# A change to a kernel

A Trainium2 kernel in raw Bass. Each change is traced through the code before it is run; then its result is given, and at the end why.

## The inputs

From the reference program:

~~~python
kernel_name = 'mk_flamingo_gated_d1_seqx_r4_e6f380'
~~~

The reference program's inputs, by name, type and shape:

~~~text
x: float32 [8, 512, 256]
ctx_1024: float32 [8, 512, 256]
g_xattn: float32 [1]
g_ffn: float32 [1]
L0_xattn_igate_w: float32 [8, 768]
L0_xattn_igate_b: float32 [8]
L0_xattn_fgate_w: float32 [8, 768]
L0_xattn_fgate_b: float32 [8]
L0_xattn_ln_scale: float32 [256]
L0_ffn_w1: float32 [8, 704, 256]
L0_ffn_w2: float32 [8, 256, 704]
L0_ffn_w3: float32 [8, 704, 256]
L0_ffn_new_w1: float32 [1, 704, 256]
L0_ffn_new_w2: float32 [1, 256, 704]
L0_ffn_new_w3: float32 [1, 704, 256]
L0_ffn_gate_weight: float32 [8, 256]
L0_ffn_new_gate_weight: float32 [1, 256]
L0_ffn_gate_bias: float32 [1]
~~~

## The kernel

This version passes the check below. Parts that the changes do not touch are left out, as marked.

~~~python
from contextlib import ExitStack
import concourse.bass as bass
from concourse import mybir
ALU = mybir.AluOpType
ACT = mybir.ActivationFunctionType
AX = mybir.AxisListType
F32 = mybir.dt.float32
BF16 = mybir.dt.bfloat16
I32 = mybir.dt.int32
U32 = mybir.dt.uint32
P = 128
NB, S, D, NH = 8, 512, 256, 8
DH = D // NH
DV = DH + 1
NC = S // P
NT = NB * NC
BH = NB * NH
TOK = NB * S
NE, HID, TOPK = 9, 704, 2
KD = D // P
HG = 4
NM = 6
HREM = HID - 5 * P
W13 = KD * 2 * HID
W2C = NM * D
WE = W13 + W2C
WALL = NE * WE
WCH = WALL // NT
SLOT = 256
FULL, HALF = 32, 8
GRP = FULL // HALF + 1
STEPS = FULL + HALF
NQ = 2 * FULL + HALF
W3 = 3
NAHEAD = 4
YW = D + 16
SKIP = 8192.0
LN_EPS, N_EPS, TOP_EPS = 1e-5, 1e-6, 1e-20
SCALE = float(1.0 / DH ** 0.5)
NEG = -1e30
def build(nc, x, kv, wgate, fib, lnrow, gsc, wroute, rbias, wts, out):
    with ExitStack() as ctx:
        def sb(name, shape, dt=F32):
            return ctx.enter_context(nc.sbuf_tensor(name, shape, dt))
        def sem(name):
            return ctx.enter_context(nc.semaphore(name))
        def dram(name, shape, dt):
            return nc.dram_tensor(name, shape, dt, kind="Internal").ap()
        e_d = dram("e_d", [BH, S], F32); dec_d = dram("dec_d", [BH, NC], F32)
        am_d = dram("am_d", [NB, 3 * NH, 2, S], BF16)
        w_d = dram("w_d", [P, 2, WALL], BF16)
        y_d = dram("y_d", [TOK, YW], F32)
        bank = ctx.enter_context(nc.psum_tensor("bank", [P, 8, 512], F32))
        rowj = sb("rowj", [P, P]); rowjb = sb("rowjb", [P, P], BF16); pairj = sb("pairj", [P, HALF]); pcol = sb("pcol", [P, 1]); blk = sb("blk", [P, HG * DV])
        tokp1 = sb("tokp1", [P, NT])
        identf = sb("identf", [P, P]); identb = sb("identb", [P, P], BF16)
        upperb = sb("upperb", [P, P], BF16); onesb = sb("onesb", [P, P], BF16)
        maskb = sb("maskb", [P, P], BF16); sel24 = sb("sel24", [24, NH], BF16)
        selt = sb("selt", [24, NH]); blkm = sb("blkm", [P, HG * DV]); blkt = sb("blkt", [P, HG * DV])
        eps_c = sb("eps_c", [P, 1]); one_c = sb("one_c", [P, 1])
        ones_row = sb("ones_row", [P, S])
        wg = sb("wg", [P, 6, 2 * NH]); wwin = sb("wwin", [P, 4, 3 * BH]); fib_s = sb("fib_s", [1, P])
        lnr = sb("lnr", [P, D]); gs = sb("gs", [P, 2]); tg = sb("tg", [P, 2]); lsg = sb("lsg", [P, D])
        wr = sb("wr", [P, KD, NE]); rb = sb("rb", [P, NE])
        col = sb("col", [P, NT, 2 * NH]); dec = sb("dec", [P, NB, 2, NC])
        h = sb("h", [P, NC, D])
        xc = [sb(f"xc{w}", [P, NC, D]) for w in range(2)]; st2 = sb("st2", [P, NC, 6]); st3 = sb("st3", [P, NC, 6])
        mv = sb("mv", [P, NC, 2, 2]); lv = sb("lv", [P, NC, 2]); rs = sb("rs", [P, NC, 2])
        x2 = sb("x2", [P, NC, D]); y = sb("y", [P, NC, D])
        yT = [sb(f"yT{w}", [P, KD, P]) for w in range(2)]; lg = sb("lg", [P, NT, NE])
        attn_ctx = ExitStack()
        def attn(name, shape, dt=F32):
            return attn_ctx.enter_context(nc.sbuf_tensor(name, shape, dt))
        qT = attn("qT", [P, NB, NC, D]); kT = attn("kT", [P, NB, NC, D])
        vb = [attn(f"vb{w}", [P, NC, NH * DV]) for w in range(2)]
        EB = [attn(f"EB{w}", [P, 2, S]) for w in range(2)]; qE = [attn(f"qE{w}", [P, D]) for w in range(2)]
        amb = [attn(f"amb{w}", [24, 2, S], BF16) for w in range(2)]
        Dm = [[attn(f"Dm{w}{g}", [P, 512]) for g in range(2)] for w in range(2)]
        Cm = [[attn(f"Cm{w}{g}", [P, 512]) for g in range(2)] for w in range(2)]
        kw = [attn(f"kw{w}", [P, D]) for w in range(2)]; St = [attn(f"St{w}", [P, 2, HG * DV]) for w in range(2)]
        Ut = attn("Ut", [P, 2, HG * DV])
        n1 = attn("n1", [P, NH]); n2 = attn("n2", [P, NH]); n3 = attn("n3", [P, NH])
        wst = [attn(f"wst{w}", [P, WCH]) for w in range(2)]
        whl = [attn(f"whl{w}", [P, 2, WCH], BF16) for w in range(2)]
        early_ctx = ExitStack()
        def early(name, shape, dt=F32):
            return early_ctx.enter_context(nc.sbuf_tensor(name, shape, dt))
        xa = [early(f"xa{n}", [P, NC, D]) for n in range(NB)]
        qn = [(x2, y)[u // NC][:, u % NC, :] for u in range(8)]
        stA = early("stA", [P, NT, 6]); mvA = early("mvA", [P, NT, 2]); lvA = early("lvA", [P, NT]); rsA = early("rsA", [P, NT])
        early_ctx.close()
        g1 = early("g1", [BH, S]); g2 = early("g2", [BH, S]); g3 = early("g3", [BH, S])
        lf = early("lf", [BH, S]); cs = early("cs", [BH, S]); ga = early("ga", [BH, S]); gm = early("gm", [BH, S])
        r1 = early("r1", [BH, S]); r2 = early("r2", [BH, S])
        ap = [early(f"ap{k}", [BH, S], BF16) for k in range(3)]
        mp = [early(f"mp{k}", [BH, S], BF16) for k in range(3)]
        gw = early("gw", [BH, S]); gE = early("gE", [BH, S]); gn = early("gn", [BH, S]); gd = early("gd", [BH, NC])
        gdx = early("gdx", [BH, NC])
        early_ctx.close()
        attn_ctx.close()
        s_iota = sem("s_iota"); s_const = sem("s_const"); s_small = sem("s_small"); s_tanh = sem("s_tanh")
        s_wz = sem("s_wz"); s_wwin = sem("s_wwin"); s_lsg = sem("s_lsg")
        a_x = [sem(f"a_x{n}") for n in range(NB)]; a_k = [sem(f"a_k{n}") for n in range(NB)]
        a_st = sem("a_st"); a_mv = sem("a_mv"); a_lv = sem("a_lv"); a_rs = sem("a_rs"); a_q = sem("a_q")
        a_tr = sem("a_tr"); a_qt = sem("a_qt"); a_gp = sem("a_gp")
        g_act = sem("g_act"); g_pl = sem("g_pl"); g_dve = sem("g_dve"); g_am = sem("g_am"); g_col = sem("g_col")
        g_dec = sem("g_dec"); g_e = sem("g_e"); s_dec = sem("s_dec"); g_cols = sem("g_cols")
        b_kv = [sem(f"b_kv{w}") for w in range(2)]
        b_am = [sem(f"b_am{w}") for w in range(2)]; b_e = [sem(f"b_e{w}") for w in range(2)]; b_qe = sem("b_qe")
        b_dl = sem("b_dl"); b_s = sem("b_s"); b_D = sem("b_D"); b_C = sem("b_C")
        b_kw = sem("b_kw"); b_ut = sem("b_ut"); b_st = sem("b_st")
        b_h = sem("b_h"); b_n = sem("b_n"); b_ho = sem("b_ho")
        w_in = [sem(f"w_in{w}") for w in range(2)]; w_hi = sem("w_hi"); w_lo = sem("w_lo")
        w_out = [sem(f"w_out{w}") for w in range(2)]
        c_x = [sem(f"c_x{w}") for w in range(2)]; c_st2 = sem("c_st2"); c_mv2 = sem("c_mv2"); c_st3 = sem("c_st3"); c_mv3 = sem("c_mv3")
        c_lv = sem("c_lv"); c_rs = sem("c_rs"); c_xa = sem("c_xa"); c_xn = sem("c_xn"); c_x2 = sem("c_x2"); c_y = sem("c_y"); c_yT = sem("c_yT"); c_yc = sem("c_yc")
        c_lp = sem("c_lp"); c_lg = sem("c_lg"); c_x2o = [sem(f"c_x2o{c}") for c in range(NC)]; c_yo = [sem(f"c_yo{c}") for c in range(NC)]
        s_pace = sem("s_pace")
        def fence(eng):
            eng.sem_inc(s_pace, 1)
        def ge(eng, sem, val):
            if isinstance(val, int):
                if val > 0:
                    eng.wait_ge(sem, val)
                return
            eng.wait_ge(sem, val)
            if eng.engine in (nc.sync.engine, nc.gpsimd.engine):
                fence(eng)
        x_v = x.rearrange("(t p) d -> p t d", p=P)
# ... lines 130 to 133 left out
        def consts_pool(pool):
            nc.gpsimd.iota(rowj[:, :], [[1, P]], base=0, channel_multiplier=0,
                           allow_small_or_imprecise_dtypes=True).then_inc(s_iota, 1)
            nc.gpsimd.iota(pcol[:, :], [[1, 1]], base=0, channel_multiplier=1,
                           allow_small_or_imprecise_dtypes=True).then_inc(s_iota, 1)
            nc.gpsimd.iota(blk[:, :].rearrange("p (h e) -> p h e", e=DV), [[DH, HG], [0, DV]], base=0,
                           channel_multiplier=0, allow_small_or_imprecise_dtypes=True).then_inc(s_iota, 1)
            nc.gpsimd.iota(tokp1[:, :], [[P, NT]], base=1, channel_multiplier=1,
                           allow_small_or_imprecise_dtypes=True).then_inc(s_iota, 1)
            nc.gpsimd.iota(pairj[:, :].rearrange("p (g j) -> p g j", j=2), [[1, HALF // 2], [0, 2]], base=FULL,
                           channel_multiplier=0, allow_small_or_imprecise_dtypes=True).then_inc(s_iota, 1)
            nc.gpsimd.memset(wwin[:, :, :], 0.0).then_inc(s_wz, 1)
        NCONST = 14
        def consts_dve(dve):
# ... lines 148 to 164 left out
        def wwin_dve(dve):
            dve.wait_ge(s_small, 16 * 6)
            dve.wait_ge(s_wz, 1)
            for n, i in enumerate((1, 0)):
                dst = wwin[:, :, BH * (n + 1):BH * (n + 1) + NH]
                gate = wg[:, :, i * NH:(i + 1) * NH]
                nc.vector.tensor_copy(dst[:, 0:2, :], gate[:, 0:2, :]).then_inc(s_wwin, 1)
                nc.vector.tensor_tensor(dst[:, 2:4, :], gate[:, 2:4, :], gate[:, 4:6, :], ALU.add).then_inc(s_wwin, 1)
        def lsg_dve(dve):
            dve.wait_ge(s_tanh, 1)
            nc.vector.tensor_scalar(lsg[:, :], lnr[:, :], tg[:, 0:1], None, ALU.mult).then_inc(s_lsg, 1)
        def consts_act(act):
            act.wait_ge(s_small, 16 * 6)
            nc.scalar.activation(tg[:, :], gs[:, :], ACT.Tanh).then_inc(s_tanh, 1)
        def a_x_sync(sp, n):
            sp.dma_start(xa[n][:, :, :], x_v[:, n * NC:(n + 1) * NC, :]).then_inc(a_x[n], 16)
        def a_k_sync(sp, n):
            sp.dma_start(kT[:, n, :, :], k_v[:, n * NC:(n + 1) * NC, 0:D]).then_inc(a_k[n], 16)
        def a_stats_dve(dve, n):
            ge(dve, a_x[n], 16)
            for c in range(NC):
                nc.vector.bn_stats(stA[:, n * NC + c, :], xa[n][:, c, :]).then_inc(a_st, 1)
            ge(dve, a_st, n * NC + NC)
            for c in range(NC):
                nc.vector.bn_aggr(mvA[:, n * NC + c, :], stA[:, n * NC + c, :]).then_inc(a_mv, 1)
        def a_qn_dve(dve, n):
            ge(dve, a_rs, n + 1)
            ge(dve, a_tr, n * 2 - 2)
            for c in range(NC):
                t = n * NC + c
                nc.vector.tensor_scalar(qn[(n % 2) * NC + c][:, :], xa[n][:, c, :], mvA[:, t, 0:1], rsA[:, t:t + 1],
                                        ALU.subtract, ALU.mult).then_inc(a_q, 1)
        def a_norm_act(act, n):
            ts = slice(n * NC, (n + 1) * NC)
            ge(act, a_mv, n * NC + NC)
            nc.scalar.activation(lvA[:, ts], mvA[:, ts, 1], ACT.Ln, bias=eps_c[:, 0:1]).then_inc(a_lv, 1)
            ge(act, a_lv, n + 1)
            nc.scalar.activation(rsA[:, ts], lvA[:, ts], ACT.Exp, scale=-0.5).then_inc(a_rs, 1)
        def a_qt_act(act, n):
            for v in range(2):
                ge(act, a_tr, n * 2 + (v + 1))
                nc.scalar.copy(qT[:, n, 2 * v:2 * v + 2, :].rearrange("p c d -> p (c d)"),
                               bank[:, 2 * (n % 2) + v, :]).then_inc(a_qt, 1)
        GATES = bank[:, 4, :]
        def a_pe_bias(pe):
            pe.wait_ge(s_small, 16 * 6)
            nc.tensor.matmul(GATES, fib_s[0:1, :], ones_row[0:1, :], start=True, stop=False)
        def a_pe_gates(pe, n):
            o = BH - n * NH
            ge(pe, a_k[n], 16)
            for k in range(KD):
                nc.tensor.matmul(GATES, wwin[:, KD + k, o:o + P], kT[:, n, :, k * P:(k + 1) * P], start=False, stop=False)
            ge(pe, a_qt, n * 2 + 2)
            for k in range(KD):
                mm = nc.tensor.matmul(GATES, wwin[:, k, o:o + P], qT[:, n, :, k * P:(k + 1) * P], start=False,
                                      stop=(n == NB - 1 and k == KD - 1))
            mm.then_inc(a_gp, 1)
        def a_pe_turn(pe, n):
            for v in range(2):
                ge(pe, a_q, n * NC + (2 * v + 2))
                ge(pe, a_qt, n * 2 + (v - 3))
                for j in range(2):
                    for k in range(KD):
                        mm = nc.tensor.transpose(bank[:, 2 * (n % 2) + v, (2 * j + k) * P:(2 * j + k + 1) * P],
                                                 qn[(n % 2) * NC + 2 * v + j][:, k * P:(k + 1) * P], identf[:, :])
                mm.then_inc(a_tr, 1)
        def ends(t):
            return t[:, :].rearrange("p (c s) -> p c s", c=NC)[:, :, P - 1:P]
        def g_actf_all(act):
            act.wait_ge(a_gp, NB)
            nc.scalar.activation(g1[:, :], GATES[0:BH, :], ACT.Abs).then_inc(g_act, 1)
            act.wait_ge(g_act, 1)
            nc.scalar.activation(g2[:, :], g1[:, :], ACT.Exp, scale=-1.0).then_inc(g_act, 1)
            act.wait_ge(g_act, 2)
            nc.scalar.activation(g3[:, :], g2[:, :], ACT.Ln, bias=one_c[0:BH, 0:1]).then_inc(g_act, 1)
            act.wait_ge(g_dve, 14)
            nc.scalar.activation(gw[:, :], g1[:, :], ACT.Exp).then_inc(g_act, 1)
            nc.scalar.activation(gn[:, :], g3[:, :], ACT.Exp, scale=-1.0).then_inc(g_act, 1)
            nc.scalar.activation(gdx[:, :], gd[:, :], ACT.Exp).then_inc(g_act, 1)
            nc.scalar.activation(gE[:, :], g2[:, :], ACT.Exp).then_inc(g_act, 1)
            act.wait_ge(g_col, 1)
            for k in range(2):
                src = bank[:, 2 + k, 0:NC * BH].rearrange("p (c b h) -> p b c h", c=NC, b=NB)
                dst = col[:, :, k * NH:(k + 1) * NH].rearrange("p (b c) h -> p b c h", b=NB)
                nc.scalar.copy(dst, src).then_inc(g_cols, 1)
        def g_pe_all(pe):
            pe.wait_ge(g_act, 5)
            for k, src in enumerate((gw, gn)):
                for c in range(NC):
                    mm = nc.tensor.transpose(bank[:, 2 + k, c * BH:(c + 1) * BH], src[:, c * P:(c + 1) * P],
                                             identf[0:BH, 0:BH])
            mm.then_inc(g_col, 1)
            b_s_pe(pe, 0)
            b_dl_pe(pe, 0)
            pe.wait_ge(g_cols, 2)
        def g_dvef(dve):
            V = nc.vector
            dve.wait_ge(g_act, 3)
            V.scalar_tensor_tensor(lf[:, :], GATES[0:BH, :], 0.0, g3[:, :], ALU.min, ALU.subtract).then_inc(g_dve, 1)
            dve.wait_ge(g_dve, 1)
            V.tensor_tensor_scan(cs[:, :], ones_row[0:BH, :], lf[:, :], 0.0, ALU.mult, ALU.add).then_inc(g_dve, 1)
            dve.wait_ge(g_dve, 2)
            V.tensor_tensor(ga[:, :], GATES[BH:2 * BH, :], cs[:, :], ALU.subtract).then_inc(g_dve, 1)
            dve.wait_ge(g_dve, 3)
            V.tensor_tensor_scan(gm[:, :], ga[:, :], ga[:, :], -3e38, ALU.max, ALU.max).then_inc(g_dve, 1)
# ... lines 270 to 274 left out
            dve.wait_ge(g_dve, 5)
            V.scalar_tensor_tensor(r2[:, :], gm[:, :], -1.0, mp[0][:, :], ALU.mult, ALU.subtract).then_inc(g_dve, 1)
            V.memset(gd[:, 0:1], 0.0).then_inc(g_dve, 1)
            dve.wait_ge(g_dve, 6)
            V.tensor_copy(mp[1][:, :], r2[:, :]).then_inc(g_dve, 1)
            V.tensor_tensor(gd[:, 1:NC], me[:, 0:NC - 1], me[:, 1:NC], ALU.subtract).then_inc(g_dve, 1)
            dve.wait_ge(g_dve, 8)
            V.tensor_tensor(mp[2][:, :], r2[:, :], mp[1][:, :], ALU.subtract).then_inc(g_dve, 1)
            V.tensor_tensor(c4(g1), c4(ga), m_end.to_broadcast([BH, NC, P]), ALU.subtract).then_inc(g_dve, 1)
            V.memset(g2[:, 0:P], 0.0).then_inc(g_dve, 1)
            V.tensor_tensor(c4(g2)[:, 1:NC, :], m_end[:, 0:NC - 1, :].to_broadcast([BH, NC - 1, P]), c4(gm)[:, 1:NC, :],
                            ALU.subtract).then_inc(g_dve, 1)
            V.tensor_tensor(g3[:, :], cs[:, :], gm[:, :], ALU.add).then_inc(g_dve, 1)
        def g_pool(pool):
            G = nc.gpsimd
            pool.wait_ge(g_dve, 3)
            G.tensor_copy(ap[0][:, :], ga[:, :]).then_inc(g_pl, 1)
            pool.wait_ge(g_pl, 1)
            G.tensor_tensor(r1[:, :], ga[:, :], ap[0][:, :], ALU.subtract).then_inc(g_pl, 1)
            pool.wait_ge(g_pl, 2)
            G.tensor_copy(ap[1][:, :], r1[:, :]).then_inc(g_pl, 1)
            pool.wait_ge(g_pl, 3)
            G.tensor_tensor(ap[2][:, :], r1[:, :], ap[1][:, :], ALU.subtract).then_inc(g_pl, 1)
        def g_sync(sp):
            for k in range(3):
                sp.wait_ge(g_pl, (1, 3, 4)[k])
                sp.dma_start(am_d[:, k * NH:(k + 1) * NH, 0, :], ap[k][:, :]).then_inc(g_am, 16)
                sp.wait_ge(g_dve, (5, 8, 10)[k])
                sp.dma_start(am_d[:, k * NH:(k + 1) * NH, 1, :], mp[k][:, :]).then_inc(g_am, 16)
        def g_e_sync(sp):
            sp.wait_ge(g_act, 6)
            sp.dma_start(dec_d, gdx[:, :]).then_inc(g_dec, 16)
            sp.wait_ge(g_act, 7)
            sp.dma_start(e_d, gE[:, :]).then_inc(g_e, 16)
            sp.wait_ge(g_dec, 16)
            for j in range(HG):
                src = dec_d.rearrange("(b g j) c -> j b g c", g=2, j=HG)[j:j + 1]
                sp.dma_start(dec[DH * j:DH * (j + 1), :, :, :], src.to_broadcast([DH, NB, 2, NC])).then_inc(s_dec, 16)
            sp.wait_ge(g_e, 16)
        UO = 2 * P
        LG0 = 2 * P
        vv = lambda t: vb[t // NC % 2][:, t % NC, :]
        hp = bank[:, 2, 0:NH * DV].rearrange("p (g h e) -> p g h e", g=2, e=DV)
        states = lambda t: t // NC * 3 + min(t % NC, 3)
        def b_sync(sp, b):
            w = b % 2
            ge(sp, b_dl, 2 * NC * (b - 1))
            sp.dma_start(amb[w][:, :, :], am_d[b:b + 1, :, :, :].rearrange("o k x s -> (o k) x s")).then_inc(b_am[w], 16)
            ge(sp, b_h, NC * (b - 1))
            sp.dma_start(vb[w][:, :, :], v_v[:, b * NC:(b + 1) * NC, D:D + NH * DV]).then_inc(b_kv[w], 16)
        def b_e_sync(sp, b):
            ge(sp, b_qe, (b - 1) * 3)
            src = e_d.rearrange("(b g j) s -> b j g s", g=2, j=HG)[b:b + 1].rearrange("o j g s -> (o j) g s")
            for j in range(HG):
                sp.dma_start(EB[b % 2][DH * j:DH * (j + 1), :, :], src[j:j + 1].to_broadcast([DH, 2, S])).then_inc(b_e[b % 2], 16)
        def w_sync(sp, n):
            w = n % 2
            ge(sp, w_hi, n - 1)
            ge(sp, w_lo, n - 1)
            sp.dma_start(wst[w][:, :], wts[:, n * WCH:(n + 1) * WCH]).then_inc(w_in[w], 16)
        def w_hi_act(act, n):
            w = n % 2
            ge(act, w_in[w], 16 * (n // 2) + 16)
            ge(act, w_out[w], 16 * (n // 2))
            nc.scalar.copy(whl[w][:, 0, :], wst[w][:, :]).then_inc(w_hi, 1)
        def w_store(act, n):
            w = n % 2
            ge(act, w_lo, n + 1)
            ge(act, w_hi, n + 1)
            act.dma_start(w_d[:, :, n * WCH:(n + 1) * WCH], whl[w][:, :, :]).then_inc(w_out[w], 16)
        def w_pool(pool, n):
            w = n % 2
            ge(pool, w_hi, n + 1)
            ge(pool, w_out[w], 16 * (n // 2))
            nc.gpsimd.tensor_tensor(whl[w][:, 1, :], wst[w][:, :], whl[w][:, 0, :], ALU.subtract).then_inc(w_lo, 1)
        def b_s_pe(pe, t):
            b, c = t // NC, t % NC
            ge(pe, b_C, 2 * t)
            ge(pe, b_st, states(max(t - 1, 0)))
            for g in range(2):
                for j in range(HG):
                    rows = slice(DH * j, DH * (j + 1))
                    mm = nc.tensor.matmul(bank[:, 4 + j, g * P:(g + 1) * P], kT[rows, b, c, g * P:(g + 1) * P],
                                          qT[rows, b, c, g * P:(g + 1) * P], start=True, stop=True)
            if t and c:
                u = t - 1
                ge(pe, b_kw, states(u) + 1)
                for g in range(2):
                    mm = nc.tensor.matmul(bank[:, 4 + g, UO:UO + HG * DV], kw[u % 2][:, g * P:(g + 1) * P],
                                          vv(u)[:, g * HG * DV:(g + 1) * HG * DV], start=True, stop=True)
            mm.then_inc(b_s, 1)
        def b_dl_pe(pe, t):
            b, c = t // NC, t % NC
            am = amb[b % 2][:, :, c * P:(c + 1) * P]
            ge(pe, b_am[b % 2], b // 2 * 16 + 16)
            for g in range(2):
                ge(pe, b_D, 2 * t + g - 1)
                dl = bank[:, g, :]
                nc.tensor.matmul(dl, identb[:, :], maskb[:, :].unsqueeze(1).to_broadcast([P, HG, P]),
                                 start=True, stop=False)
                nc.tensor.matmul(dl, am[:, 0, :],
                                 sel24[:, g * HG:(g + 1) * HG].unsqueeze(2).to_broadcast([24, HG, P]),
                                 start=False, stop=False)
                for j in range(HG):
                    mm = nc.tensor.matmul(bank[:, g, j * P:(j + 1) * P],
                                          sel24[:, g * HG + j:g * HG + j + 1].to_broadcast([24, P]), am[:, 1, :],
                                          start=False, stop=(j == HG - 1))
                mm.then_inc(b_dl, 1)
        def b_pv_pe(pe, t):
            b, c = t // NC, t % NC
            ge(pe, b_ho, t)
            if c:
                ge(pe, b_st, b * 3 + c)
                ge(pe, b_qe, b * 3 + c)
                for g in range(2):
                    nc.tensor.matmul(hp[:, g, :, :].rearrange("p h e -> p (h e)"), qE[t % 2][:, g * P:(g + 1) * P],
                                     St[(c - 1) % 2][:, g, :], start=(g == 0), stop=False)
            ge(pe, b_kv[b % 2], b // 2 * 16 + 16)
            for g in range(2):
                ge(pe, b_C, 2 * t + g + 1)
                for j in range(HG):
                    hd = g * HG + j
                    mm = nc.tensor.matmul(hp[:, g, j, :], Cm[t % 2][g][:, j * P:(j + 1) * P], vv(t)[:, hd * DV:(hd + 1) * DV],
                                          start=(c == 0 and hd == 0), stop=(hd == NH - 1))
            mm.then_inc(b_h, 1)
        def b_exp_act(act, t):
            for g in range(2):
                ge(act, b_dl, 2 * t + g + 1)
                ge(act, b_C, 2 * t + g - 3)
                nc.scalar.activation(Dm[t % 2][g][:, :], bank[:, g, :], ACT.Exp).then_inc(b_D, 1)
        def b_kw_pool(pool, t):
            b, c = t // NC, t % NC
            if c < NC - 1:
                ge(pool, b_kv[b % 2], b // 2 * 16 + 16)
                ge(pool, b_s, t)
                vk = vv(t).rearrange("p (h e) -> p h e", e=DV)[:, :, 0:DH]
                nc.gpsimd.tensor_tensor(kw[t % 2][:, :].rearrange("p (h e) -> p h e", e=DH), vk,
                                        col[:, t, 0:NH].unsqueeze(2).to_broadcast([P, NH, DH]), ALU.mult).then_inc(b_kw, 1)
        def b_qe_pool(pool, t):
            b, c = t // NC, t % NC
            if c:
                ge(pool, b_e[b % 2], 16 * HG * (b // 2 + 1))
                ge(pool, b_h, t - 1)
                nc.gpsimd.tensor_tensor(qE[t % 2][:, :].rearrange("p (g s) -> p g s", g=2),
                                        qT[:, b, c, :].rearrange("p (g s) -> p g s", g=2),
                                        EB[b % 2][:, :, c * P:(c + 1) * P], ALU.mult).then_inc(b_qe, 1)
        def b_c_dve(dve, t):
            for g in range(2):
                ge(dve, b_D, 2 * t + g + 1)
                ge(dve, b_s, t + 1)
                ge(dve, b_h, t - 1)
                by4 = lambda a: a.rearrange("p (j s) -> p j s", j=HG)
                nc.vector.scalar_tensor_tensor(by4(Cm[t % 2][g][:, :]), bank[:, 4:8, g * P:(g + 1) * P], SCALE,
                                               by4(Dm[t % 2][g][:, :]), ALU.mult, ALU.mult).then_inc(b_C, 1)
        def b_st_dve(dve, t):
            V = nc.vector
            b, c = t // NC, t % NC
            if c < NC - 1:
                ge(dve, b_s, t + 2)
                ub = bank[:, 4:6, UO:UO + HG * DV]
                mask = blkm[:, :].unsqueeze(1).to_broadcast([P, 2, HG * DV])
                if c == 0:
                    ge(dve, b_h, t)
                    V.scalar_tensor_tensor(St[0][:, :, :], ub, SCALE, mask, ALU.mult, ALU.mult).then_inc(b_st, 1)
                else:
                    V.scalar_tensor_tensor(Ut[:, :, :], ub, SCALE, mask, ALU.mult, ALU.mult).then_inc(b_ut, 1)
                    if t == 1:
                        ge(dve, s_dec, 16 * HG)
                    ge(dve, b_ut, b * 2 + c)
                    ge(dve, b_h, t)
                    for g in range(2):
                        ins = V.scalar_tensor_tensor(St[c % 2][:, g, :], St[1 - c % 2][:, g, :], dec[:, b, g, c:c + 1],
                                                     Ut[:, g, :], ALU.mult, ALU.add)
                    ins.then_inc(b_st, 1)
        def b_h_dve(dve, t):
            V = nc.vector
            c = t % NC
            ge(dve, b_h, t + 1)
            byg = lambda a: a.rearrange("p (g h) -> p g h", g=2)
            x = hp[:, :, :, DH]
            V.scalar_tensor_tensor(byg(n1[:, :]), x, -1.0, byg(col[:, t, NH:2 * NH]), ALU.mult, ALU.max).then_inc(b_n, 1)
            ge(dve, b_n, t * 4 + 1)
            V.scalar_tensor_tensor(byg(n2[:, :]), x, 0.0, byg(n1[:, :]), ALU.add, ALU.max).then_inc(b_n, 1)
# ... lines 458 to 462 left out
            ge(dve, c_xn, t - 3)
            V.tensor_tensor(h[:, c, :].rearrange("p (g h e) -> p g h e", g=2, e=DH), hp[:, :, :, 0:DH],
                            byg(n3[:, :]).unsqueeze(3).to_broadcast([P, 2, HG, DH]), ALU.mult).then_inc(b_ho, 1)
        def c_sync(sp, b):
            w = b % 2
            ge(sp, c_x2, NC * (b - 1))
            sp.dma_start(xc[w][:, :, :], x_v[:, b * NC:(b + 1) * NC, :]).then_inc(c_x[w], 16)
        def c_x2_store(sp, t):
            ge(sp, c_x2, t + 1)
            sp.dma_start(ov[:, t, :], x2[:, t % NC, :]).then_inc(c_x2o[t % NC], 16)
        def c_y_store(sp, t):
            ge(sp, c_y, t + 1)
            sp.dma_start(yv[:, t, :], y[:, t % NC, :]).then_inc(c_yo[t % NC], 16)
        def c_sth_dve(dve, t):
            V = nc.vector
            c = t % NC
            ge(dve, b_ho, t + 1)
            V.bn_stats(st2[:, c, :], h[:, c, :]).then_inc(c_st2, 1)
            ge(dve, c_st2, t + 1)
            ge(dve, c_xn, t - 3)
            V.bn_aggr(mv[:, c, 0, :], st2[:, c, :]).then_inc(c_mv2, 1)
        def c_stx_dve(dve, t):
            V = nc.vector
            c = t % NC
            ge(dve, c_x2, t + 1)
            V.bn_stats(st3[:, c, :], x2[:, c, :]).then_inc(c_st3, 1)
            ge(dve, c_st3, t + 1)
            ge(dve, c_y, t - 3)
            V.bn_aggr(mv[:, (c + 2) % NC, 1, :], st3[:, c, :]).then_inc(c_mv3, 1)
        def c_hn_dve(dve, t):
            c = t % NC
            ge(dve, c_rs, t + 1)
            ge(dve, c_mv2, t + 1)
            ge(dve, c_y, t - 3)
            ge(dve, c_x2o[c], 16 * (t // NC))
            nc.vector.tensor_scalar(x2[:, c, :], h[:, c, :], mv[:, c, 0, 0:1], rs[:, c, 0:1], ALU.subtract, ALU.mult).then_inc(c_xn, 1)
        def c_y_dve(dve, t):
            c = t % NC
            r = (c + 2) % NC
            ge(dve, c_rs, t + 3)
            ge(dve, c_mv3, t + 1)
            ge(dve, c_yT, t - 3)
            ge(dve, c_yo[c], 16 * (t // NC))
            nc.vector.tensor_scalar(y[:, c, :], x2[:, c, :], mv[:, r, 1, 0:1], rs[:, r, 1:2], ALU.subtract, ALU.mult).then_inc(c_y, 1)
        def c_rs_act(act, t):
            r = t % NC
            lo, hi = (0 if t < NT else 1), (2 if t >= 2 else 1)
            ge(act, c_mv2, min(t + 1, NT))
            ge(act, c_mv3, t - 1)
            ge(act, c_xn, t - 3)
            ge(act, c_y, t - 5)
            nc.scalar.activation(lv[:, r, lo:hi], mv[:, r, lo:hi, 1], ACT.Ln, bias=eps_c[:, 0:1]).then_inc(c_lv, 1)
            ge(act, c_lv, t + 1)
            nc.scalar.activation(rs[:, r, lo:hi], lv[:, r, lo:hi], ACT.Exp, scale=-0.5).then_inc(c_rs, 1)
        def c_yc_act(act, t):
            ge(act, c_yT, t + 1)
            ge(act, c_lp, t - 1)
            nc.scalar.copy(yT[t % 2][:, :, :].rearrange("p k t -> p (k t)"), bank[:, 3, 0:KD * P]).then_inc(c_yc, 1)
        def c_lg_act(act, b):
            ge(act, c_lp, NC * (b + 1))
            nc.scalar.copy(lg[:, b * NC:(b + 1) * NC, :].rearrange("p c e -> p (c e)"),
                           bank[:, 3, LG0:LG0 + NC * NE]).then_inc(c_lg, 1)
        def c_pool(pool, t):
            G = nc.gpsimd
            b, c = t // NC, t % NC
            ge(pool, c_xn, t + 1)
            G.tensor_tensor(x2[:, c, :], x2[:, c, :], lsg[:, :], ALU.mult).then_inc(c_xa, 1)
            ge(pool, c_xa, t + 1)
            ge(pool, c_x[b % 2], 16 * (b // 2) + 16)
            G.tensor_tensor(x2[:, c, :], x2[:, c, :], xc[b % 2][:, c, :], ALU.add).then_inc(c_x2, 1)
        def c_T_pe(pe, t):
            ge(pe, c_y, t + 1)
            ge(pe, c_yc, t)
            for k in range(KD):
                mm = nc.tensor.transpose(bank[:, 3, k * P:(k + 1) * P], y[:, t % NC, k * P:(k + 1) * P], identf[:, :])
            mm.then_inc(c_yT, 1)
        def c_lg_pe(pe, t):
            b, c = t // NC, t % NC
            ge(pe, c_yc, t + 1)
            ge(pe, c_lg, b)
            for k in range(KD):
                mm = nc.tensor.matmul(bank[:, 3, LG0 + c * NE:LG0 + (c + 1) * NE], yT[t % 2][:, k, :], wr[:, k, :],
                                      start=(k == 0), stop=(k == KD - 1))
            mm.then_inc(c_lp, 1)
        def slot_pe(pe, t):
            if 0 <= t < NT:
                b_pv_pe(pe, t)
            if 1 <= t + 2 < NT:
                b_s_pe(pe, t + 2)
            if 1 <= t + 3 < NT:
                b_dl_pe(pe, t + 3)
            if 0 <= t - 5 < NT:
                c_lg_pe(pe, t - 5)
            if 0 <= t - 4 < NT:
                c_T_pe(pe, t - 4)
        def slot_act(act, t):
            if 1 <= t + 2 < NT:
                b_exp_act(act, t + 2)
            if 0 <= t - 5 < NT:
                c_yc_act(act, t - 5)
            if t >= 9 and (t - 9) % NC == 0:
                c_lg_act(act, (t - 9) // NC)
            if 0 <= t - 1 < NT + 2:
                c_rs_act(act, t - 1)
            n = t + NAHEAD
            if t >= 0 and n < NT:
                w_hi_act(act, n)
            if t >= 0 and n < NT + 1:
                w_store(act, n - 1)
        def slot_dve(dve, t):
            if 0 <= t < NT:
                b_h_dve(dve, t)
            if 0 <= t + 1 < NT - 1:
                b_st_dve(dve, t + 1)
            if 0 <= t + 2 < NT:
                b_c_dve(dve, t + 2)
            if 0 <= t - 1 < NT:
                c_hn_dve(dve, t - 1)
            if 0 <= t < NT:
                c_sth_dve(dve, t)
            if 0 <= t - 2 < NT:
                c_stx_dve(dve, t - 2)
            if 0 <= t - 3 < NT:
                c_y_dve(dve, t - 3)
        def slot_pool(pool, t):
            if 1 <= t + 2 < NT:
                b_kw_pool(pool, t + 2)
            if 0 <= t + 1 < NT:
                b_qe_pool(pool, t + 1)
            if 0 <= t - 1 < NT:
                c_pool(pool, t - 1)
            if t >= 0 and t + NAHEAD < NT:
                w_pool(pool, t + NAHEAD)
        def slot_sync(sp, t):
            b, c = t // NC, t % NC
            if t + NAHEAD < NT:
                w_sync(sp, t + NAHEAD)
            if c == 0 and b + 1 < NB:
                b_sync(sp, b + 1)
            if c == 1 and 1 <= b and b + 1 < NB:
                b_e_sync(sp, b + 1)
            if c == 2 and 1 <= b + 1 < NB:
                c_sync(sp, b + 1)
            if 0 <= t - 2 < NT:
                c_x2_store(sp, t - 2)
            if 0 <= t - 4 < NT:
                c_y_store(sp, t - 4)
        V_ = sb("topv", [P, NT, 8]); I_ = sb("topi", [P, NT, 8], U32)
# ... lines 611 to 618 left out
        PI = sb("PI", [P, NE]); PX = sb("PX", [P, NE]); OI = sb("OI", [P, NE]); OX = sb("OX", [P, NE])
# ... lines 620 to 628 left out
        R_ = [sb(f"R{w}", [P, 2, NC, P], BF16) for w in range(2)]; Qe = [sb(f"Qe{w}", [P, 2, NC, NQ], BF16) for w in range(2)]
        Qv = [sb(f"Qv{w}", [P, 2, NC, 2, NQ], BF16) for w in range(2)]; T1 = sb("T1", [P, NQ])
        TG = sb("TG", [P, NQ], I32); TS = sb("TS", [P, NQ], I32); TE = sb("TE", [P, STEPS, NE]); tA = sb("tA", [P, NQ]); tB = sb("tB", [P, NQ])
        r_ch = sem("r_ch"); r_act = sem("r_act"); r_mb = sem("r_mb"); r_rk = sem("r_rk"); r_cw = sem("r_cw")
        r_cwo = sem("r_cwo"); r_eoff = sem("r_eoff"); r_R = sem("r_R"); r_Q = sem("r_Q"); r_mm = sem("r_mm")
        r_qv = sem("r_qv")
        r_tab = sem("r_tab")
        def r_dve(dve):
            V = nc.vector
            n = [0]
            def step(ins):
                n[0] += 1
                ins.then_inc(r_ch, 1)
                dve.wait_ge(r_ch, n[0])
# ... lines 643 to 732 left out
        def instep(tab, half):
            t = tab[:, :].rearrange("p (g c) -> p g c", g=HALF)
            return t[:, :, 2 * (GRP - 1):2 * GRP - 1] if half else t[:, :, 0:2 * (GRP - 1)]
        def bypos(tab, half):
            t = tab[:, 2 * FULL:NQ] if half else tab[:, 0:2 * FULL]
            return t.rearrange("p (g c) -> p g c", g=HALF)
        def r_onehot_dve(dve, i):
            V = nc.vector
            w, t0 = i % 2, i * NC
            ge(dve, r_qv, i - 1)
            V.tensor_tensor(Qe[w][:, :, :, :], rowjb[:, 0:NQ].unsqueeze(1).unsqueeze(1).to_broadcast([P, 2, NC, NQ]),
                            qkb[:, :, t0:t0 + NC].unsqueeze(3).to_broadcast([P, 2, NC, NQ]), ALU.is_equal).then_inc(r_Q, 1)
            ge(dve, r_mm, i - 1)
            V.tensor_tensor(R_[w][:, :, :, :], rowjb[:, :].unsqueeze(1).unsqueeze(1).to_broadcast([P, 2, NC, P]),
                            rkb[:, :, t0:t0 + NC].unsqueeze(3).to_broadcast([P, 2, NC, P]), ALU.is_equal).then_inc(r_R, 1)
        def r_onehot_act(act, i):
            w, t0 = i % 2, i * NC
            ge(act, r_Q, i + 1)
            ge(act, r_mm, i - 1)
            nc.scalar.activation(Qv[w][:, :, :, 0, :].rearrange("p k t q -> p (k t) q"),
                                 Qe[w][:, :, :, :].rearrange("p k t q -> p (k t) q"), ACT.Identity, scale=tokp1[:, 0:1])
            for t in range(NC):
                ins = nc.scalar.activation(Qv[w][:, :, t, 1, :], Qe[w][:, :, t, :], ACT.Copy, scale=float(t0 + t))
            ins.then_inc(r_qv, 1)
        def r_onehot_pe(pe, i):
            w = i % 2
            ge(pe, r_R, i + 1)
            ge(pe, r_qv, i + 1)
            for k in range(2):
                for t in range(NC):
                    mm = nc.tensor.matmul(bank[:, 2, 0:2 * NQ], R_[w][:, k, t, :], Qv[w][:, k, t, :, :].rearrange("p v q -> p (v q)"),
                                          start=(i == 0 and k == 0 and t == 0), stop=(i == NB - 1 and k == 1 and t == NC - 1))
            mm.then_inc(r_mm, 1)
        def r_tab_dve(dve):
            V = nc.vector
# ... lines 768 to 794 left out
        def f_w1_sync(sp, s, w):
            e = sp.value_load(eoff[0:1, bass.ds(s, 1)], min_val=0, max_val=(NE - 1) * WE)
            ge(sp, f_l1, (s - 2) * NM)
            sp.dma_start(w13[w][:, :, :], w_d[:, :, bass.ds(e, W13)]).then_inc(f_w1[w], 16)
        def f_w2_sync(sp, s, w):
            e = sp.value_load(eoff[0:1, bass.ds(s, 1)], min_val=0, max_val=(NE - 1) * WE)
            ge(sp, f_y, s - 1)
            sp.dma_start(w2_[w][:, :, :], w_d[:, :, bass.ds(e + W13, W2C)]).then_inc(f_w2[w], 16)
        tiles = lambda s: 1 if s % GRP == GRP - 1 else 2
        column = lambda s: (s // GRP) * (2 * GRP - 1) + 2 * (s % GRP)
        def landed(s, w=None):
            return sum(16 * tiles(k) for k in range(s + 1) if w in (None, k % 2))
        def f_gather(pool, s):
            w = s % 2
            ge(pool, f_T, s - 1)
            ge(pool, f_cwt, s - 1)
            for j in range(tiles(s)):
                c0 = column(s) + j
                nc.gpsimd.indirect_dma_start(xg[w][:, j, :], None, y_d,
                                             bass.IndirectOffsetOnAxis(ap=TG[:, c0:c0 + 1], axis=0)).then_inc(f_xg[w], 16)
        def f_scatter(pool, s):
            w = s % 2
            ge(pool, f_out, landed(s - 1))
            ge(pool, f_res, s + 1)
            for j in range(tiles(s)):
                c0 = column(s) + j
                nc.gpsimd.indirect_dma_start(out, bass.IndirectOffsetOnAxis(ap=TS[:, c0:c0 + 1], axis=0),
                                             res[w][:, j, :], None, bounds_check=TOK - 1, oob_is_err=False,
                                             compute_op=ALU.add).then_inc(f_out, 16)
        XT = lambda w: bank[:, w, :].rearrange("p (k t) -> p k t", k=KD)
        def f_T_pe(pe, s):
            w = s % 2
            ge(pe, f_xg[w], landed(s, w))
            ge(pe, f_xl, s - 1)
            for j in range(tiles(s)):
                for k in range(KD):
                    mm = nc.tensor.transpose(XT(w)[:, k, j * P:(j + 1) * P], xg[w][:, j, k * P:(k + 1) * P], identf[:, :])
            mm.then_inc(f_T, 1)
        def products(dst, pairs):
            for n, (l, r) in enumerate(pairs):
                mm = nc.tensor.matmul(dst, l, r, start=(n == 0), stop=(n == len(pairs) - 1))
            return mm
        def f_l1_pe(pe, s):
# ... lines 838 to 842 left out
            for m in range(NM):
# ... lines 844 to 846 left out
                for q in range(2 if m < NM - 1 else 1):
                    pairs = []
                    for k in range(KD):
                        c0 = k * 2 * HID + (2 * m + q) * P
                        H_, L_ = wt[:, 0, c0:c0 + P], wt[:, 1, c0:c0 + P]
                        pairs += [(H_, xh[w][:, k, 0:N]), (H_, xl[w][:, k, 0:N]), (L_, xh[w][:, k, 0:N])]
                    mm = products(bank[:, bk, q * SLOT:q * SLOT + N], pairs)
                mm.then_inc(f_l1, 1)
        def f_l2_pe(pe, s):
            w = s % 2
# ... lines 857 to 860 left out
            for j in range(tiles(s)):
# ... lines 862 to 869 left out
                mm = products(bank[:, 6 + w, j * D:(j + 1) * D], pairs)
            mm.then_inc(f_y, 1)
        def f_x_act(act, s):
            w, N = s % 2, tiles(s) * P
            ge(act, f_T, s + 1)
            ge(act, f_l1, s * NM - NM)
            nc.scalar.copy(xh[w][:, :, 0:N], XT(w)[:, :, 0:N]).then_inc(f_xh, 1)
        def f_x_dve(dve, s):
            V = nc.vector
            w, nj = s % 2, tiles(s)
            N = nj * P
            ge(dve, f_xg[w], landed(s, w))
            ge(dve, f_cws, s - 1)
            V.tensor_tensor(cwt[w][:, 0:nj, :], xg[w][:, 0:nj, D:D + NE], TE[:, s:s + 1, :].to_broadcast([P, nj, NE]),
                            ALU.mult).then_inc(f_cwt, 1)
            ge(dve, f_xh, s + 1)
            ge(dve, f_l1, s * NM - NM)
            V.tensor_tensor(xl[w][:, :, 0:N], XT(w)[:, :, 0:N], xh[w][:, :, 0:N], ALU.subtract).then_inc(f_xl, 1)
        def f_h_act(act, s):
            w, N = s % 2, tiles(s) * P
            def hi(m):
                K = P if m < NM - 1 else HREM
                n = s * NM + m
                ge(act, f_hf, n + 1)
                if m == 0:
                    ge(act, f_y, s - 1)
                nc.scalar.copy(hh[w][0:K, m, 0:N], hf[m % 3][0:K, 0:N]).then_inc(f_hh, 1)
            for m in range(NM):
                K = P if m < NM - 1 else HREM
# ... lines 899 to 905 left out
        def f_h_dve(dve, s):
            V = nc.vector
            w, nj = s % 2, tiles(s)
            N = nj * P
            def lo(m):
                n = s * NM + m
                ge(dve, f_hh, n + 1)
                if m == 0:
                    ge(dve, f_y, s - 1)
                if m < NM - 1:
                    V.tensor_tensor(hl_[w][:, m, 0:N], hf[m % 3][:, 0:N], hh[w][:, m, 0:N], ALU.subtract).then_inc(f_hl, 1)
                else:
                    V.tensor_tensor(hh[w][HREM:P, m, 0:N], hf[m % 3][0:HREM, 0:N], hh[w][0:HREM, m, 0:N],
                                    ALU.subtract).then_inc(f_hl, 1)
            ge(dve, f_cwt, s + 1)
            ge(dve, f_res, s - 1)
# ... lines 922 to 936 left out
        def f_e_dve(dve, s):
            w = s % 2
            ge(dve, f_y, s + 1)
            ge(dve, f_cws, s + 1)
            ge(dve, f_out, landed(s - 2))
            for j in range(tiles(s)):
                ins = nc.vector.tensor_scalar(res[w][:, j, :], bank[:, 6 + w, j * D:(j + 1) * D], cws[w][:, j:j + 1], None,
                                              ALU.mult)
            ins.then_inc(f_res, 1)
        block = ctx.enter_context(nc.Block())
        @block.sync
        def _(sp):
# ... lines 949 to 961 left out
            c_sync(sp, 0)
            sp.dma_start(vb[0][:, :, :], v_v[:, 0:NC, D:D + NH * DV]).then_inc(b_kv[0], 16)
            for n in range(2, NAHEAD):
                w_sync(sp, n)
            g_sync(sp)
# ... lines 967 to 992 left out
                    f_w1_sync(sp, s + 2, (s + 2) % W3)
        @block.scalar
        def _(act):
            act.wait_ge(s_const, NCONST)
            consts_act(act)
            nc.scalar.preload_act_table_set("natural_log_exp_and_others")
            a_norm_act(act, 0)
            for n in range(NB):
                if n < NB - 1:
                    a_norm_act(act, n + 1)
                a_qt_act(act, n)
            w_hi_act(act, 0)
            w_hi_act(act, 1)
            g_actf_all(act)
            b_exp_act(act, 0)
            for n in range(2):
                w_store(act, n)
                w_hi_act(act, n + 2)
            w_store(act, 2)
            for t in range(-1, NT + 6):
                slot_act(act, t)
            act.wait_ge(r_act, 1)
            nc.scalar.activation(er[:, :, :], zr[:, :, :], ACT.Exp, scale=-1.0).then_inc(r_act, 1)
            for i in range(NB):
                r_onehot_act(act, i)
            f_x_act(act, 0)
            for s in range(STEPS):
                f_h_act(act, s)
                if s + 1 < STEPS:
                    f_x_act(act, s + 1)
        @block.vector
        def _(dve):
            consts_dve(dve)
# ... lines 1026 to 1038 left out
            f_x_dve(dve, 0)
            for s in range(STEPS):
                f_h_dve(dve, s)
                if s + 1 < STEPS:
                    f_x_dve(dve, s + 1)
                if s:
                    f_e_dve(dve, s - 1)
            f_e_dve(dve, STEPS - 1)
        @block.gpsimd
        def _(pool):
            consts_pool(pool)
            pool.wait_ge(s_lsg, 1)
            for n in range(2):
                w_pool(pool, n)
            g_pool(pool)
            pool.wait_ge(g_cols, 2)
            b_kw_pool(pool, 0)
            for n in range(2, NAHEAD):
                w_pool(pool, n)
            for t in range(-1, NT + 1):
                slot_pool(pool, t)
            pool.wait_ge(r_tab, 8)
            pool.wait_ge(r_cwo, 16)
            for c in range(NC):
                pool.wait_ge(c_x2o[c], 16 * NB)
            for s in range(3):
                f_gather(pool, s)
            for s in range(3, STEPS):
                f_gather(pool, s)
                f_scatter(pool, s - 3)
            for s in range(STEPS - 3, STEPS):
                f_scatter(pool, s)
            pool.wait_ge(f_out, landed(STEPS - 1))
        @block.tensor
        def _(pe):
            pe.wait_ge(s_const, NCONST)
# ... lines 1075 to 1085 left out
            mb = Mb[:, :, :].rearrange("p e t -> p (e t)")
            nc.tensor.matmul(bank[:, 0, 0:NE * NT], upperb[:, :], mb, start=True, stop=True).then_inc(r_rk, 1)
            nc.tensor.matmul(bank[:, 1, 0:NE * NT], onesb[:, :], mb, start=True, stop=True).then_inc(r_rk, 1)
            for i in range(NB):
                r_onehot_pe(pe, i)
# ... lines 1091 to 1098 left out
_IN = ['x', 'kv', 'wgate', 'fib', 'lnrow', 'gsc', 'wroute', 'rbias', 'wts']
def layout(i):
# ... lines 1101 to 1104 left out
    kT = ctx.transpose(0, 2, 1).reshape(NT, KD, P, P).transpose(0, 2, 1, 3).reshape(NT, P, D)
    v = np.concatenate([ctx.reshape(NT, P, NH, DH), np.ones((NT, P, NH, 1), np.float32)], -1).reshape(NT, P, NH * DV)
    kv = np.concatenate([kT, v], -1)
    gw = np.concatenate([a['L0_xattn_igate_w'], a['L0_xattn_fgate_w']], 0).T
    wgate = gw.reshape(6, P, 2 * NH).transpose(1, 0, 2)
    fib = np.concatenate([np.tile(a['L0_xattn_fgate_b'], NB), np.tile(a['L0_xattn_igate_b'], NB)])[None]
    lnrow = np.tile(a['L0_xattn_ln_scale'][None], (P, 1))
    gsc = np.tile(np.stack([a['g_xattn'][0], a['g_ffn'][0]])[None], (P, 1))
    gate = np.concatenate([a['L0_ffn_gate_weight'], a['L0_ffn_new_gate_weight']], 0).T
    wroute = gate.reshape(KD, P, NE).transpose(1, 0, 2)
    rbias = np.tile(np.concatenate([np.zeros(NE - 1, np.float32), a['L0_ffn_gate_bias']])[None], (P, 1))
# ... lines 1116 to 1127 left out
def kernel(**inputs):
# ... lines 1129 to 1134 left out
    for name in _IN:
        v = made[name]
        arrays[f"in_{name}"] = v
        args.append(nc.dram_tensor(f"in_{name}", v.shape, _mybir.dt.from_np(v.dtype), kind="ExternalInput").ap())
    args.append(nc.dram_tensor("out_0", (TOK, D), _mybir.dt.float32, kind="ExternalOutput").ap())
# ... lines 1140 to 1143 left out
~~~

## The check

Each version is built for the chip and then run in the instruction-level simulator with its race detector on. The run must end, and the outputs must be finite and agree with the reference within bounds. A version can fail by a data race, a semaphore race, a deadlock, NaN or inf, wrong values, a read of memory that it has not written, or a refusal by the build. The simulator fills memory that was never written with NaN and refuses most reads of bytes that still belong to an earlier tile. The race detector takes semaphore waits and drains, with what follows from them, as order. Queue order serves between TensorE's matmuls and transposes, except in the row-tile case below; on another engine it does not order a compute instruction's write after an earlier compute instruction's read, whatever the distance. It also counts as data races, when nothing orders them, two engines on one PSUM bank and 32-partition quadrant, reads included; two matmuls from different row tiles of one tiling mode into one bank and quadrant; and two Pool instructions in which different Q7 cores both read or both write the same 16 partitions, the cores being counted from each operand's start partition. A wait on an engine's compute instruction covers its earlier compute instructions. Most reads of SBUF or PSUM bytes last written under another tensor's name are refused, padding included.

## Change 1, to the kernel above

~~~diff
--- before.py
+++ after.py
@@ -77,6 +77,9 @@
         amb = [attn(f"amb{w}", [24, 2, S], BF16) for w in range(2)]
         Dm = [[attn(f"Dm{w}{g}", [P, 512]) for g in range(2)] for w in range(2)]
         Cm = [[attn(f"Cm{w}{g}", [P, 512]) for g in range(2)] for w in range(2)]
+        Ch = [attn(f"Ch{k}", [P, 512], BF16) for k in range(4)]
+        Cl = [attn(f"Cl{k}", [P, 512], BF16) for k in range(4)]
+        vp = [attn(f"vp{w}", [P, 2, NH, DV], BF16) for w in range(2)]
         kw = [attn(f"kw{w}", [P, D]) for w in range(2)]; St = [attn(f"St{w}", [P, 2, HG * DV]) for w in range(2)]
         Ut = attn("Ut", [P, 2, HG * DV])
         n1 = attn("n1", [P, NH]); n2 = attn("n2", [P, NH]); n3 = attn("n3", [P, NH])
@@ -110,6 +113,7 @@
         b_dl = sem("b_dl"); b_s = sem("b_s"); b_D = sem("b_D"); b_C = sem("b_C")
         b_kw = sem("b_kw"); b_ut = sem("b_ut"); b_st = sem("b_st")
         b_h = sem("b_h"); b_n = sem("b_n"); b_ho = sem("b_ho")
+        b_Ch = sem("b_Ch"); b_Cl = sem("b_Cl"); b_vh = sem("b_vh"); b_vl = sem("b_vl")
         w_in = [sem(f"w_in{w}") for w in range(2)]; w_hi = sem("w_hi"); w_lo = sem("w_lo")
         w_out = [sem(f"w_out{w}") for w in range(2)]
         c_x = [sem(f"c_x{w}") for w in range(2)]; c_st2 = sem("c_st2"); c_mv2 = sem("c_mv2"); c_st3 = sem("c_st3"); c_mv3 = sem("c_mv3")
@@ -390,18 +394,38 @@
                     nc.tensor.matmul(hp[:, g, :, :].rearrange("p h e -> p (h e)"), qE[t % 2][:, g * P:(g + 1) * P],
                                      St[(c - 1) % 2][:, g, :], start=(g == 0), stop=False)
             ge(pe, b_kv[b % 2], b // 2 * 16 + 16)
+            ge(pe, b_vl, t + 1)
             for g in range(2):
-                ge(pe, b_C, 2 * t + g + 1)
+                ge(pe, b_Ch, 2 * t + g + 1)
+                k = 2 * (t % 2) + g
                 for j in range(HG):
+                    o = hp[:, g, j, :]
                     hd = g * HG + j
-                    mm = nc.tensor.matmul(hp[:, g, j, :], Cm[t % 2][g][:, j * P:(j + 1) * P], vv(t)[:, hd * DV:(hd + 1) * DV],
-                                          start=(c == 0 and hd == 0), stop=(hd == NH - 1))
+                    nc.tensor.matmul(o, Ch[k][:, j * P:(j + 1) * P], vp[t % 2][:, 0, hd, :], start=(c == 0 and hd == 0), stop=False)
+                    nc.tensor.matmul(o, Ch[k][:, j * P:(j + 1) * P], vp[t % 2][:, 1, hd, :], start=False, stop=False)
+                ge(pe, b_Cl, 2 * t + g + 1)
+                for j in range(HG):
+                    mm = nc.tensor.matmul(hp[:, g, j, :], Cl[k][:, j * P:(j + 1) * P], vp[t % 2][:, 0, g * HG + j, :],
+                                          start=False, stop=(g == 1 and j == HG - 1))
             mm.then_inc(b_h, 1)
         def b_exp_act(act, t):
             for g in range(2):
                 ge(act, b_dl, 2 * t + g + 1)
                 ge(act, b_C, 2 * t + g - 3)
                 nc.scalar.activation(Dm[t % 2][g][:, :], bank[:, g, :], ACT.Exp).then_inc(b_D, 1)
+        def b_ch_act(act, t):
+            ge(act, b_h, t - 1)
+            for g in range(2):
+                ge(act, b_C, 2 * t + g + 1)
+                nc.scalar.copy(Ch[2 * (t % 2) + g][:, :], Cm[t % 2][g][:, :]).then_inc(b_Ch, 1)
+        def b_v_pool(pool, t):
+            b = t // NC
+            ge(pool, b_kv[b % 2], b // 2 * 16 + 16)
+            ge(pool, b_h, t - 1)
+            v3 = vv(t).rearrange("p (h e) -> p h e", e=DV)
+            nc.gpsimd.tensor_copy(vp[t % 2][:, 0, :, :], v3).then_inc(b_vh, 1)
+            ge(pool, b_vh, t + 1)
+            nc.gpsimd.tensor_tensor(vp[t % 2][:, 1, :, :], v3, vp[t % 2][:, 0, :, :], ALU.subtract).then_inc(b_vl, 1)
         def b_kw_pool(pool, t):
             b, c = t // NC, t % NC
             if c < NC - 1:
@@ -422,10 +446,17 @@
             for g in range(2):
                 ge(dve, b_D, 2 * t + g + 1)
                 ge(dve, b_s, t + 1)
-                ge(dve, b_h, t - 1)
+                ge(dve, b_Ch, 2 * t + g - 3)
+                ge(dve, b_Cl, 2 * t + g - 3)
                 by4 = lambda a: a.rearrange("p (j s) -> p j s", j=HG)
                 nc.vector.scalar_tensor_tensor(by4(Cm[t % 2][g][:, :]), bank[:, 4:8, g * P:(g + 1) * P], SCALE,
                                                by4(Dm[t % 2][g][:, :]), ALU.mult, ALU.mult).then_inc(b_C, 1)
+        def b_cl_dve(dve, t):
+            ge(dve, b_h, t - 1)
+            for g in range(2):
+                k = 2 * (t % 2) + g
+                ge(dve, b_Ch, 2 * t + g + 1)
+                nc.vector.tensor_tensor(Cl[k][:, :], Cm[t % 2][g][:, :], Ch[k][:, :], ALU.subtract).then_inc(b_Cl, 1)
         def b_st_dve(dve, t):
             V = nc.vector
             b, c = t // NC, t % NC
@@ -564,6 +595,8 @@
                 c_lg_act(act, (t - 9) // NC)
             if 0 <= t - 1 < NT + 2:
                 c_rs_act(act, t - 1)
+            if 0 <= t + 2 < NT:
+                b_ch_act(act, t + 2)
             n = t + NAHEAD
             if t >= 0 and n < NT:
                 w_hi_act(act, n)
@@ -582,6 +615,8 @@
                 c_sth_dve(dve, t)
             if 0 <= t - 2 < NT:
                 c_stx_dve(dve, t - 2)
+            if 0 <= t + 2 < NT:
+                b_cl_dve(dve, t + 2)
             if 0 <= t - 3 < NT:
                 c_y_dve(dve, t - 3)
         def slot_pool(pool, t):
@@ -589,6 +624,8 @@
                 b_kw_pool(pool, t + 2)
             if 0 <= t + 1 < NT:
                 b_qe_pool(pool, t + 1)
+            if 1 <= t + 1 < NT:
+                b_v_pool(pool, t + 1)
             if 0 <= t - 1 < NT:
                 c_pool(pool, t - 1)
             if t >= 0 and t + NAHEAD < NT:
@@ -1055,6 +1092,7 @@
             b_kw_pool(pool, 0)
             for n in range(2, NAHEAD):
                 w_pool(pool, n)
+            b_v_pool(pool, 0)
             for t in range(-1, NT + 1):
                 slot_pool(pool, t)
             pool.wait_ge(r_tab, 8)
~~~

### Trace

1. Hunks in order.
- SBUF: `Ch` and `Cl`, four [128,512] BF16 tiles each, and `vp`, two [128,2,8,33] BF16 tiles, placed in the attention stack between `Cm` and `kw`.
- Semaphores: `b_Ch`, `b_Cl`, `b_vh`, `b_vl`.
- `b_pv_pe`: waits on `b_vl`, `b_Ch`, `b_Cl`. Each FP32 product of `Cm` with `vb` into `hp` (bank 2) becomes three BF16 products.
- New bodies: `b_ch_act` (Scalar, Cm to Ch), `b_v_pool` (Pool, vb to vp), `b_cl_dve` (Vector, Cm−Ch to Cl).
- `b_c_dve`: the wait `ge(dve, b_h, t - 1)` is replaced by waits on `b_Ch` and `b_Cl`.
- `slot_act`, `slot_dve`: calls for t+2 under the guard `0 <= t + 2 < NT`. `slot_pool`: a call for t+1 under `1 <= t + 1 < NT`. Pool block: a direct `b_v_pool(pool, 0)`.

2. Does the new space fit? Growth per partition is 4·1024 + 4·1024 + 2·1056 = 10304 bytes.
- Base tensors, rowj to lg: 38600.
- Old attention set: qT and kT 65536, vb 8448, EB 8192, qE 2048, amb 4096, Dm and Cm 16384, kw 2048, St 2112, Ut 1056, n1 to n3 96, wst 9792, whl 9792, total 129600. With the growth, 139904.
- Larger early set: xa 32768, stA 768, mvA 256, lvA 128, rsA 128, total 34048. The gate set that reuses it is 30752.
- Sum: 38600 + 139904 + 34048 = 212552. The Trainium skill's SBUF page gives about 208 KiB usable, so only about 300 bytes remain. Rounding each small tensor up to 32 bytes adds about 248 and leaves very little. It fits on these numbers, though narrowly; the builder's exact padding is not printed.

3. Are the new operands legal? The Scalar copy and the Vector subtract have SBUF operands on all 128 partitions starting at partition 0. Pool reads `vb` and `vp`, both SBUF, so the PSUM prohibition for Pool is not touched. The matmul operands are BF16 on both sides, with 128 rows, 128 stationary columns and 33 moving columns. Bank 2 holds 264 FP32 columns in `hp`, below 512. Nothing illegal is visible.

4. Is the accumulation into `hp` kept? At c=0, `start=(c == 0 and hd == 0)` is on the first Ch·vp-high product only and clears the bits for the bank. The second product at hd=0 then adds. At hd=1 the columns' bits are clear, so the first product overwrites. The Cl products come after these and add. At c=2, the qE·St product with g=0 carries start and all others follow without it. The sum is Ch·vh + Ch·vl + Cl·vh, and only the Cl·vl term is dropped. The arithmetic is sound.

5. Is `vp` ordered? Pool writes the high half, waits `b_vh` ≥ t+1, then writes the low half. Reuse of `vp[t % 2]` waits `b_h` ≥ t−1, meaning product t−2 is done. At t=0 the direct call runs before the slots. `slot_pool(-1)` gives t+1=0, which the guard with lower bound 1 skips, so t=0 is executed once. `slot_pool(0)` gives t=1, and `slot_pool(30)` gives t=31, the last. The increments total 32, and `ge(pe, b_vl, t + 1)` agrees.

6. Does dropping `b_h` from `b_c_dve` uncover Cm? Its readers are now the Scalar copy and the Vector subtract. For t=2, g=0 the waits are `b_Ch` ≥ 1 and `b_Cl` ≥ 1. For g=1 they are 2 and 2. These match the readers of t=0 provided increment 1 on `b_Ch` really belongs to t=0, g=0. That proviso leads to the Scalar side.

7. Is `b_ch_act(act, 0)` ever called? `slot_act` calls `b_ch_act(act, t + 2)`, so the call for 0 requires slot t=−2. The Scalar block is printed entire, and its loop reads `for t in range(-1, NT + 6):`. The first slot is −1, which gives `b_ch_act(act, 1)`. The older `b_exp_act` has guard `1 <= t + 2` and a direct `b_exp_act(act, 0)` before the loop. No such direct call is added for `b_ch_act`. Hence Ch[0] and Ch[1] are not written for t=0, and at most 62 of the 64 increments on `b_Ch` exist.

8. What happens on the first trips? Scalar, after `b_exp_act(act, 0)` and the weight copies, enters slot −1: `b_exp_act(act, 1)`, then `b_ch_act(act, 1)`. There `ge(act, b_h, 0)` emits nothing, and `ge(act, b_C, 2 * t + g + 1)` is `b_C` ≥ 3. The third increment of `b_C` comes from `b_c_dve(dve, 1)`.

The Vector loop's bounds lie in left-out lines, so both ways of reaching `b_c_dve(dve, 0)` are followed.
- Loop from −2, as the guard `0 <= t + 2` suggests: slot −2 runs `b_c_dve(0)`, making `b_C` = 2, then `b_cl_dve(0)`, which waits `b_Ch` ≥ 1. The only source is Scalar, which waits for `b_C` ≥ 3. Vector would supply that only in slot −1, behind its own wait.
- Loop from −1 with a separate `b_c_dve(0)`: slot −1 runs `b_c_dve(1)`, `b_C` becomes 4, and Scalar's `b_ch_act(1)` raises `b_Ch` to 2. Then `b_cl_dve(1)` waits `b_Ch` ≥ 3. That must come from `b_ch_act(2)`, which waits `b_h` ≥ 1 and `b_C` ≥ 5. `b_C` = 5 lies in Vector slot 0, behind the blocked wait.

Both branches close a cycle.

9. Can Tensor or another engine break it? `b_h` first rises in `b_pv_pe(pe, 0)`, after `ge(pe, b_Cl, 1)` and then 2, and `b_Cl` is incremented by `b_cl_dve` alone. `b_C` comes from Vector alone and `b_Ch` from Scalar alone. No other queue increments any of the three, so the cycle has no exit.

10. Could another fault be met before the hang? Up to that point the new accesses are Pool's writes of vp for t=0 and t=1, each behind the landing of vb and, for the low half, the `b_vh` wait, and Scalar and Vector accesses behind `b_C` and `b_Ch`. Tensor does not reach a new product. No read of unwritten Ch occurs, because Vector stops or, in the second branch, takes Ch[2] only after a wait that is never met.

11. Weighing: the arithmetic, vp ordering and reuse waits hold, and the space fits narrowly. The missing Scalar step for t=0 shifts every `b_Ch` count by two and makes Scalar and Vector wait on each other on every schedule. The forecast is a deadlock at the start of the attention slots.

Verdict before the run: it deadlocks (chance of passing: 3 in 100).

### Result

The version deadlocked.

~~~text
DeadlockException: Deadlock detected!
simulate(): machine quiescent with 45 timeline(s) still parked — deadlock:
  core 0 I-1044: parked on SemWait { wait: SyncWait { sync_type: semaphore, id: 150, ant_name: Some("b_C"), wait_mode: sem_ge_imm, wait_value: Some(3), wait_reg: None }, receive_overhead_ns: 8 }
  core 0 I-125: parked on SemWait { wait: SyncWait { sync_type: semaphore, id: 163, ant_name: Some("w_hi"), wait_mode: sem_ge_imm, wait_value: Some(5), wait_reg: None }, receive_overhead_ns: 0 }
  core 0 I-3476: parked on SemWait { wait: SyncWait { sync_type: semaphore, id: 157, ant_name: Some("b_Ch"), wait_mode: sem_ge_imm, wait_value: Some(1), wait_reg: None }, receive_overhead_ns: 7 }
  core 0 I-7309: parked on SemWait { wait: SyncWait { sync_type: semaphore, id: 163, ant_name: Some("w_hi"), wait_mode: sem_ge_imm, wait_value: Some(5), wait_reg: None }, receive_overhead_ns: 8 }
  core 0 I-8650: parked on SemWait { wait: SyncWait { sync_type: semaphore, id: 157, ant_name: Some("b_Ch"), wait_mode: sem_ge_imm, wait_value: Some(1), wait_reg: None }, receive_overhead_ns: 29 }
[cut]
~~~

## Trying a fix

Steps 7 and 8 found it. Scalar is parked on `b_C` ≥ 3, the wait of `b_ch_act(act, 1)` in slot −1, and two waits for `b_Ch` ≥ 1 stay unmet. Their likely owners are `b_cl_dve(0)` and `b_pv_pe(0)`. A direct `b_ch_act(act, 0)` has to be supplied.

~~~diff
--- before.py
+++ after.py
@@ -1043,4 +1043,5 @@
             g_actf_all(act)
             b_exp_act(act, 0)
+            b_ch_act(act, 0)
             for n in range(2):
                 w_store(act, n)
~~~

The call waits for `b_C` 1 and 2, which need only `b_D` and `b_s` of step 0, and it raises `b_Ch` to 2. All 64 increments then match their waits. In slot t, Scalar's `b_ch_act(t + 2)` needs `b_h` ≥ t+1 and Vector's `b_c_dve(t + 2)`, neither of which waits for it. The build already accepted the space. What remains is a fault in left-out lines or a router choice moved by the dropped low product; both seem small. Chance of passing: 88 in 100.

The patched version passed the check.

The run confirms that the direct call of stage 0 on Scalar was all the check lacked; the patched version was not run on a chip. The patch cures the fault: it supplies the missing `Ch` tiles and the first two `b_Ch` counts, loosens no wait and gives up no part of the change. Placing `b_cl_dve(0)` at one wait for `b_Ch` rests on left-out Vector lines, as the cause's "likely" says. No other printed place needs mending.

## Why change 1 failed

The deciding rule comes from the code: each queue runs in order, and each wait needs an increment that some reachable instruction makes.

Before the change, `b_pv_pe` waited on `b_C` directly, and the Scalar stage that feeds it had its stage 0 covered by the direct call `b_exp_act(act, 0)`. No count from a stage without a first trip stood in the loop.

A chip would hang too, by the Trainium skill's account in "Debugging Trainium Hangs" of unsatisfiable semaphore waits (not run).

The trace in hindsight. Step 7 decided it, and step 8's first branch gives the message's values. The Vector loop lines are left out. The unmet waits for `b_Ch` at 1 settle the doubt for that branch, since the other would park Vector at 3.

Step 10 is false for the second branch of step 8: "Tensor does not reach a new product" and "No read of unwritten Ch occurs". There `b_ch_act(act, 1)` raises `b_Ch` to 2, so `b_pv_pe(pe, 0)` passes `b_Ch` at 1 and reads `Ch[0]`, which was never written, before it waits on `b_Cl`. The cycle of waits between Scalar and Vector holds in both branches, but in that one the check could have met the unwritten read first. The run took the other branch.

Step 2's sums recount correctly: 212552 bytes, about 300 below the usable space of about 208 KiB. The patched version passed, which bears out the trace's findings in steps 4 to 6 on the arithmetic, the order of `vp` and the reuse of `Cm`.

To carry over. When a new stage is added to a software-pipelined loop at an offset such as t+2, check that the first loop index reaches stage 0 on that engine or that a direct prologue call does. Compare each engine's starting index, since a missing first trip shifts every later count of the semaphore that the stage increments.
